# A change to a kernel

A Trainium2 kernel in Tile for eight cores. Each change is traced through the code before it is run; then its result is given, and at the end why.

## The inputs

From the reference program:

~~~python
kernel_name = 'mk_adj_preln_d2_adj_r2_b9e55c'
~~~

The reference program's inputs, by name, type and shape, before any split over the cores:

~~~text
x: bfloat16 [5120, 64]
adj: bfloat16 [5120, 5120]
L0_gnn_W_u: bfloat16 [64, 64]
L0_gnn_diag_u: bfloat16 [2048]
L0_gnn_par_u: bfloat16 [2]
L0_gnn_W_i: bfloat16 [64, 64]
L0_gnn_diag_i: bfloat16 [3072]
L0_gnn_par_i: bfloat16 [2]
L0_gnn_ln_gamma: bfloat16 [64]
L0_gnn_ln_beta: bfloat16 [64]
L1_gnn_W: bfloat16 [64, 128]
~~~

## The kernel

This version passes the check below.

~~~python
import concourse.bass as bass
from concourse import mybir
from concourse.masks import make_identity
BF = mybir.dt.bfloat16
F32 = mybir.dt.float32
ALU = mybir.AluOpType
ACTF = mybir.ActivationFunctionType
AX = mybir.AxisListType
GROUPS = [list(range(8))]
P = 128
NT = 40
EPS = 1e-5
LAT = {("PE", "PE"): 0.0, ("DVE", "DVE"): 0.13, ("ACT", "ACT"): 0.05}
class Plan:
    def __init__(self):
        self.ops = []
    def op(self, engs, deps, fn, prio=0.0, ready=0.0, banks=None, frees=None):
        o = dict(engs=engs, deps=[d for d in deps if d is not None], fn=fn, prio=prio, ready=ready,
                 banks=banks, frees=frees, i=len(self.ops))
        self.ops.append(o)
        return o
    def run(self, banks):
        free = {"PE": 0.0, "DVE": 0.0, "ACT": 0.0}
        pool = {b: 0.0 for b in banks}
        left = list(self.ops)
        while left:
            best = None
            for o in left:
                if any("end" not in d for d in o["deps"]):
                    continue
                if o["banks"] and not any(x in pool for x in o["banks"]):
                    continue
                mine = None
                for eng, dur in o["engs"]:
                    t = max([o["ready"]] + [d["end"] + LAT.get((d["eng"], eng), 0.18 if eng != "NET" else 0.0)
                                            for d in o["deps"]])
                    if o["banks"]:
                        t = max(t, min(pool[x] for x in o["banks"] if x in pool))
                    t = max(t, free.get(eng, 0.0))
                    if mine is None or t + dur < mine[3] + mine[4]:
                        mine = ((t, o["prio"], o["i"]), o, eng, t, dur)
                if best is None or mine[0] < best[0]:
                    best = mine
            _, o, eng, t, dur = best
            o["eng"], o["start"], o["end"] = eng, t, t + dur
            if eng in free:
                free[eng] = t + dur
            if o["banks"]:
                b = min((x for x in o["banks"] if x in pool), key=pool.get)
                del pool[b]
                o["bank"] = b
            if o["frees"]:
                pool[o["frees"]["bank"]] = t + dur + 0.18
            left.remove(o)
        for o in sorted(self.ops, key=lambda o: o["start"]):
            o["fn"](o)
def input_shard_spec():
    mesh = ("core_a", "core_b", "hbm")
    return {"adj": (None, mesh), "x": (mesh, None)}
def kernel(tc, ins, outs):
    nc = tc.nc
    adj, x, out = ins["adj"], ins["x"], outs[0]
    ET = mybir.EngineType
    with (
        tc.sbuf_pool(name="sb", bufs=1) as sb,
        tc.sbuf_pool(name="wk", bufs=3) as wk,
        tc.psum_pool(name="ps", bufs=1) as ps,
    ):
        def bank(i, shape, dt, name):
            return ps.tile(shape, dt, offset=i * 2048, name=name)
        pl = Plan()
        V, S, T_ = nc.vector, nc.scalar, nc.tensor
        dep = mybir.DependencyInfo(mybir.DependencyClass.Sync, mybir.DependencyReason.DATA)
        xo = sb.tile([P, 5, 64], BF, name="xo")
        nc.sync.dma_start(out=xo[:], in_=x.rearrange("(k p) f -> p k f", p=P))
        nat = sb.tile([P, 8, 5, 640], BF, name="nat")
        nv = nat[:].rearrange("p s b (k m) -> p (s b) k m", k=5)
        src = adj.rearrange("(s k p) n -> p s k n", s=8, p=P)
        def load(j, n=1):
            return nc.sync.dma_start(out=nat[:, j // 5, j % 5:j % 5 + n], in_=src[:, j // 5, j % 5:j % 5 + n])
        NE = 13
        par = sb.tile([P, 2], BF, name="par")
        nc.gpsimd.dma_start(out=par[0:64], in_=ins["L0_gnn_par_u"][:].partition_broadcast(64))
        nc.gpsimd.dma_start(out=par[64:128], in_=ins["L0_gnn_par_i"][:].partition_broadcast(64))
        S.preload_act_table(ACTF.Sqrt)
        idb = sb.tile([P, P], BF, name="idb")
        make_identity(nc, idb[:])
        wui = sb.tile([P, 64], BF, name="wui")
        dg = sb.tile([NT, P], BF, name="dg")
        load(0, 3)
        nc.sync.dma_start(out=wui[0:64], in_=ins["L0_gnn_W_u"][:, :])
        nc.sync.dma_start(out=wui[64:128], in_=ins["L0_gnn_W_i"][:, :])
        load(3, 2)
        nc.sync.dma_start(out=dg[0:16], in_=ins["L0_gnn_diag_u"].rearrange("(j p) -> j p", p=P))
        nc.sync.dma_start(out=dg[16:40], in_=ins["L0_gnn_diag_i"].rearrange("(j p) -> j p", p=P))
        load(5, 2)
        load(7)
        for j in range(8, NE):
            load(j)
        w1 = sb.tile([64, P], BF, name="w1")
        nc.gpsimd.dma_start(out=w1[:], in_=ins["L1_gnn_W"][:, :])
        gam = sb.tile([P, 64], BF, name="gam")
        nc.gpsimd.dma_start(out=gam[:], in_=ins["L0_gnn_ln_gamma"][:].partition_broadcast(P))
        bet = sb.tile([P, 64], BF, name="bet")
        nc.gpsimd.dma_start(out=bet[:], in_=ins["L0_gnn_ln_beta"][:].partition_broadcast(P))
        w1t = sb.tile([P, P], BF, name="w1t")
        nc.gpsimd.memset(w1t[:], 0.0)
        tb = sb.tile([P, 5, 65], BF, name="tb")
        nc.gpsimd.memset(tb[:, :, 64:65], 1.0)
        u = sb.tile([P, 5, P], BF, name="u")
        nc.gpsimd.memset(u[:], 0.0)
        epst = sb.tile([P, 1], F32, name="epst")
        V.memset(epst[:], EPS)
        adjT = sb.tile([P, NT, 5, P], BF, name="adjT")
        eall = sb.tile([P, 8, 5, 64], BF, name="eall")
        rcv1 = [sb.tile([P, 8, 65], BF, name=f"rcv1_{b}") for b in range(5)]
        rcv2 = [sb.tile([P, 8, 64], BF, name=f"rcv2_{b}") for b in range(5)]
        fin = [sb.tile([32, 8, 4, 64], BF, name=f"fin_{b}") for b in range(5)]
        bufs = [eall, *rcv1, *rcv2, *fin]
        with (
            tc.manual_schedule(engines={ET.PE, ET.DVE, ET.Activation, ET.SP}),
            tc.collective(replica_groups=GROUPS, shared_outs=[t[:] for t in bufs], sems=17) as cc,
        ):
            def send(dst, srct, sem, **kw):
                inc = cc.remote_dma_broadcast_einops(dst, srct, remote_sem=cc.sems[sem], **kw)
                cc.wait_inc(cc.sems[sem], inc, acquire=[dst])
            def dve(dur, deps, fn, **kw):
                return pl.op([("DVE", dur)], deps, lambda o: fn(), **kw)
            def act(dur, deps, fn, **kw):
                return pl.op([("ACT", dur)], deps, lambda o: fn(), **kw)
            def pe(dur, deps, fn, **kw):
                return pl.op([("PE", dur)], deps, lambda o: fn(), **kw)
            def net(dur, deps, fn, **kw):
                return pl.op([("NET", dur)], deps, lambda o: fn(), **kw)
            def bc(ap):
                return ap.unsqueeze(2).to_broadcast([P, 5, 64])
            zero = sb.tile([P, 512], BF, name="zero")
            V.memset(zero[:], 0.0)
            pid = V.partition_id()
            wu = bank(5, [P, 512], F32, "wu")
            for _ in range(9):
                T_.matmul(wu[:], lhsT=zero[:, 0:P], rhs=zero[:], start=True, stop=True)
            pp = sb.tile([P, 1], F32, name="pp")
            wf = sb.tile([P, 64], F32, name="wf")
            wsum = sb.tile([P, 2], F32, name="wsum")
            wc = sb.tile([P, 64], BF, name="wc")
            w_1 = act(0.35, [], lambda: S.activation(wf[:], wui[:], ACTF.Copy, accum_out=wsum[:, 0:1]), ready=4.1, prio=-8)
            w_2 = act(0.2, [w_1], lambda: S.mul(wsum[:, 1:2], wsum[:, 0:1], -1.0 / 64), prio=-8)
            w_3 = act(0.25, [w_2], lambda: S.activation(wf[:], wf[:], ACTF.Identity, bias=wsum[:, 1:2]), prio=-8)
            w_0 = dve(0.07, [], lambda: V.tensor_mul(pp[:], par[:, 0:1], par[:, 1:2]), ready=5.2, prio=-7)
            w_4 = act(0.25, [w_3, w_0], lambda: S.activation(wc[:], wf[:], ACTF.Copy, scale=pp[:]), prio=-8)
            setup = bank(0, [P, 1024], BF, "setup")
            mu = sb.tile([P, 5, 1], F32, name="mu")
            mo = sb.tile([P, 2, 5], F32, name="mo")
            mask = sb.tile([P, 2, NT], F32, name="mask")
            V.memset(mask[:], 0.0)
            V.memset(mask[:, 0, 0:16], 1.0)
            V.memset(mask[:, 1, 16:40], 1.0)
            V.tensor_copy(mo[:], mask[:, :, bass.ds(pid * 5, 5)])
            d_0 = None
            d_1 = pe(0.06, [], lambda: T_.transpose(setup[:, 0:NT], dg[:], idb[0:NT, 0:NT]), ready=5.3, prio=-9)
            d_2 = dve(0.1, [d_1], lambda: V.tensor_copy(mu[:], setup[:, bass.ds(pid * 5, 5)].unsqueeze(2)), prio=-9)
            bs = sb.tile([P, 5, 6], F32, name="bs")
            mv = sb.tile([P, 5, 2], F32, name="mv")
            sd = sb.tile([P, 5], F32, name="sd")
            r0 = sb.tile([P, 5], F32, name="r0")
            xm = sb.tile([P, 5, 64], F32, name="xm")
            rm = sb.tile([P, 2, 5], F32, name="rm")
            hd = sb.tile([P, 5, 2, 64], BF, name="hd")
            ego = sb.tile([P, 5, 64], F32, name="ego")
            em0 = sb.tile([P, 5], F32, name="em0")
            egoc = sb.tile([P, 5, 64], F32, name="egoc")
            def f_bs():
                for k in range(5):
                    V.bn_stats(bs[:, k, :], xo[:, k, :])
            def f_ba():
                for k in range(5):
                    V.bn_aggr(mv[:, k, :], bs[:, k, :])
            l_1 = dve(0.65, [], f_bs, ready=2.3, prio=-9)
            l_2 = dve(0.4, [l_1], f_ba, prio=-9)
            l_3 = act(0.2, [l_2], lambda: S.activation(sd[:], mv[:, :, 1], ACTF.Sqrt, bias=epst[:]), prio=-9)
            l_4 = dve(0.4, [l_2], lambda: V.tensor_sub(xm[:], xo[:], bc(mv[:, :, 0])), prio=-9)
            l_5 = dve(0.1, [l_3], lambda: V.reciprocal(r0[:], sd[:]), prio=-9)
            l_6 = dve(0.1, [l_5, d_0], lambda: V.tensor_mul(
                rm[:], mo[:], r0[:].unsqueeze(1).to_broadcast([P, 2, 5])), prio=-9)
            HK = ((0, 3), (3, 5))
            def f_hd(h, t):
                a, b = HK[h]
                V.scalar_tensor_tensor(hd[:, a:b, t, :], xm[:, a:b], 0.0,
                                       rm[:, t, a:b].unsqueeze(2).to_broadcast([P, b - a, 64]), ALU.max, ALU.mult)
            l_7 = [[dve(0.27 - 0.07 * h, [l_6, l_4], lambda h=h, t=t: f_hd(h, t), prio=-9) for t in range(2)]
                   for h in range(2)]
            l_8 = dve(0.4, [l_5, l_4, *l_7[1]], lambda: V.scalar_tensor_tensor(
                ego[:], xm[:], 0.0, bc(r0[:]), ALU.max, ALU.mult), prio=-5)
            l_9 = dve(0.4, [l_8], lambda: V.reduce_sum(em0[:], ego[:], AX.X), prio=-5)
            l_10 = dve(0.4, [l_9], lambda: V.scalar_tensor_tensor(
                egoc[:], bc(em0[:]), -1.0 / 64, ego[:], ALU.mult, ALU.add), prio=-5)
            eTs = sb.tile([P, 5, P], BF, name="eTs")
            et = sb.tile([P, 5, 64], F32, name="et")
            eo = [sb.tile([P, b - a, 64], BF, name=f"eo{a}") for a, b in HK]
            ep = {}
            def f_eT(h):
                a, b = HK[h]
                ep["T", h] = bank(7 - 6 * h, [P, b - a, P], BF, f"eT{h}")
                for k in range(a, b):
                    T_.transpose(ep["T", h][:, k - a, :], hd[:, k].rearrange("p t f -> p (t f)"), idb[:])
            def f_eTs(h):
                a, b = HK[h]
                (V.tensor_copy if h else S.copy)(eTs[:, a:b], ep["T", h][:])
            def f_em(h):
                a, b = HK[h]
                ep["e", h] = bank(h, [P, b - a, 64], F32, f"em{h}")
                for k in range(a, b):
                    T_.matmul(ep["e", h][:, k - a, :], lhsT=eTs[:, k, :], rhs=wc[:], start=(k == a), stop=True,
                              skip_group_check=True)
            def f_mu(h):
                a, b = HK[h]
                V.tensor_mul(et[:, a:b], ep["e", h][:], mu[:, a:b].to_broadcast([P, b - a, 64]))
            def f_eo(h):
                a, b = HK[h]
                ep["i", h] = V.tensor_add(eo[h][:], et[:, a:b], egoc[:, a:b])
            def f_eg(h):
                a, b = HK[h]
                send(eall[:, :, a:b, :], eo[h][:], 15 + h, repeat="R p k f -> S p R k f")
                if h:
                    for j in range(NE, NT):
                        ld = load(j)
                        if j == NE:
                            tc.add_manual_dep(ld.ins, ep["i", 1].ins.name, dep,
                                              reason="the gather takes the DMA engines first")
            e_5 = []
            for h in range(2):
                n = 3 - h
                e_1 = pe(0.06 * n, l_7[h], lambda h=h: f_eT(h), prio=-9)
                e_2 = (dve if h else act)(0.3, [e_1], lambda h=h: f_eTs(h), prio=-9)
                e_3 = pe(0.03 * n, [e_2, w_4, d_2], lambda h=h: f_em(h), prio=-9)
                e_4 = dve(0.07 + 0.07 * n, [e_3, d_2], lambda h=h: f_mu(h), prio=-9)
                e_4 = dve(0.07 + 0.07 * n, [e_4, l_10], lambda h=h: f_eo(h), prio=-9)
                e_5.append(net(1.9 + 0.5 * h, [e_4], lambda h=h: f_eg(h)))
            ta = bank(6, [P, 5, 64], F32, "ta")
            def arrive(j):
                return (4.4, 4.4, 4.4, 5.1, 5.1, 6.1, 6.1, 6.6)[j] if j < 8 else 6.6 + 0.497 * (j - 7) + (1.9 if j >= NE else 0.0)
            ptile = {}
            def f_t(o, j):
                pt = ptile[j] = bank(o["bank"], [P, 5, P], BF, f"pt{j}")
                for k in range(5):
                    T_.transpose(pt[:, k, :], nv[:, j, k, :], idb[:])
            def f_tc(o, j):
                if o["eng"] == "DVE":
                    V.tensor_copy(adjT[:, j], ptile[j][:])
                else:
                    S.copy(adjT[:, j], ptile[j][:])
            na = [0]
            def f_a(j):
                for k in range(5):
                    T_.matmul(ta[:, k, :], lhsT=nv[:, j, k, :], rhs=eall[:, j // 5, j % 5, :],
                              start=(na[0] == 0 and k == 0), stop=(na[0] == NT - 1), skip_group_check=True)
                na[0] += 1
            evac, a_ops = {}, []
            for j in range(NT):
                t_op = pl.op([("PE", 0.31)], [], lambda o, j=j: f_t(o, j), ready=arrive(j),
                             banks=(3, 5) if j % 5 == 4 else (2, 3, 4, 5), prio=103.5 if j % 5 == 4 else 50)
                evac[j] = pl.op([("DVE", 0.4), ("ACT", 0.58)], [t_op], lambda o, j=j: f_tc(o, j), prio=-3, frees=t_op)
                a_ops.append(pe(0.16, [e_5[1 if j % 5 > 2 else 0]], lambda j=j: f_a(j), ready=arrive(j), prio=20))
            base = sb.tile([P, 5, 64], F32, name="base")
            def f_base():
                nc.gpsimd.tensor_add(base[:], ego[:], xo[:])
                nc.gpsimd.tensor_add(base[:], base[:], bet[:].unsqueeze(1).to_broadcast([P, 5, 64]))
            def f_w1():
                eT = ep["w"] = bank(7, [P, 1, P], BF, "w1T")
                T_.transpose(eT[0:64, 0, 0:64], w1[:, 0:64], idb[0:64, 0:64])
                T_.transpose(eT[0:64, 0, 64:128], w1[:, 64:128], idb[0:64, 0:64])
            net(0.0, [l_8, e_5[1]], f_base)
            q_1 = pe(0.1, [e_5[1]], f_w1, prio=15)
            q_2 = act(0.2, [q_1], lambda: S.copy(w1t[0:64, :], ep["w"][0:64, 0, :]), prio=12)
            t_1 = [act(0.34, a_ops, lambda: S.copy(tb[:, :, 0:64], ta[:]), prio=-5)]
            x2 = sb.tile([P, 5, 64], F32, name="x2")
            y0 = sb.tile([P, 5, 64], F32, name="y0")
            deg = sb.tile([P, 5], F32, name="deg")
            rdeg = sb.tile([P, 5], F32, name="rdeg")
            g = sb.tile([P, 5, 64], BF, name="g")
            y = sb.tile([P, 5, 64], BF, name="y")
            hps, hss = {}, {}
            def f_b(b, s):
                half, q = divmod(s, 4)
                if q == 0:
                    hps[b, half] = bank((7, 6, 4)[(2 * b + half) % 3], [P, 4, 65], F32, f"hp{b}_{half}")
                for k in range(5):
                    T_.matmul(hps[b, half][:, q, :], lhsT=adjT[:, 5 * s + b, k, :], rhs=tb[:, k, :],
                              start=(q == 0 and k == 0), stop=(k == 4), skip_group_check=True)
            def f_hs(o, b, half):
                if half == 0:
                    hss[b] = sb.tile([P, 8, 65], BF, name=f"hs{b}")
                (V.tensor_copy if o["eng"] == "DVE" else S.copy)(hss[b][:, 4 * half:4 * half + 4, :], hps[b, half][:])
            def f_bsend(b):
                send(rcv1[b][:], hss[b][:], b, rearrange="R p S f -> S p R f")
            bn, b_units, b_evac = {}, [], {}
            for b in range(5):
                units = []
                for s in range(8):
                    d = [*t_1, evac[5 * s + b], *units[-1:]]
                    n = 2 * b + s // 4
                    if n >= 3:
                        d.append(b_evac[divmod(n - 3, 2)])
                    units.append(pe(0.165, d, lambda b=b, s=s: f_b(b, s), prio=100 + b))
                    if s % 4 == 3:
                        b_evac[b, s // 4] = pl.op([("DVE", 0.34)] if (b, s) == (4, 3) else [("ACT", 0.28)], units[-4:],
                                                  lambda o, b=b, half=s // 4: f_hs(o, b, half), prio=-4)
                bn[b] = net(1.25, [b_evac[b, 0], b_evac[b, 1]], lambda b=b: f_bsend(b))
                b_units += units
            cbs, sts, uss, zs, pair = {}, {}, {}, {}, {}
            def f_r(b):
                if b < 3:
                    pair[b] = bank(b, [P, 2, 256], F32, f"cb{b}")
                cb = cbs[b] = pair[b % 3][:, b // 3, :]
                sts[b] = sb.tile([P, 24], F32, name=f"st{b}")
                zs[b] = sb.tile([P, 64], F32, name=f"z{b}")
                uss[b] = sb.tile([P, P], BF, name=f"us{b}")
                for s in range(8):
                    T_.matmul(cb[:, 0:65], lhsT=idb[:], rhs=rcv1[b][:, s, :], start=(s == 0), stop=(s == 7))
            def f_sq(b):
                junk = wk.tile([P, 64], F32, name="junk")
                S.activation(junk[:], cbs[b][:, 0:64], ACTF.Square, accum_out=sts[b][:, 0:1])
            def f_sd(b):
                S.activation(sts[b][:, 1:2], sts[b][:, 0:1], ACTF.Sqrt, bias=epst[:], scale=1.0 / 64)
            def f_z(b):
                V.scalar_tensor_tensor(zs[b][:], cbs[b][:, 0:64], sts[b][:, 2:3], gam[:], ALU.mult, ALU.mult)
            def f_x2(b):
                V.tensor_add(x2[:, b], zs[b][:], base[:, b])
            def f_sd2(b):
                S.activation(sts[b][:, 12:13], sts[b][:, 11:12], ACTF.Sqrt, bias=epst[:])
            def f_u(b):
                V.tensor_scalar(u[:, b, 0:64], x2[:, b], sts[b][:, 10:11], 0.0, ALU.subtract, ALU.max)
            def f_uT(b):
                T_.transpose(cbs[b][:, 0:64].bitcast(BF), u[:, b], idb[:])
            def f_us(b):
                V.tensor_copy(uss[b][:], cbs[b][:, 0:64].bitcast(BF))
            def f_g(b):
                T_.matmul(cbs[b][:, 65:193], lhsT=uss[b][:], rhs=w1t[:], start=True, stop=True)
            def f_gs(b):
                V.tensor_scalar(g[:, b], cbs[b][:, 129:193], sts[b][:, 13:14], None, ALU.mult)
            def f_y0(b):
                V.scalar_tensor_tensor(y0[:, b], cbs[b][:, 65:129], sts[b][:, 13:14], x2[:, b], ALU.mult, ALU.add)
            def f_rd(b):
                S.activation(deg[:, b:b + 1], cbs[b][:, 64:65], ACTF.Copy, bias=1.0)
            gs, done = {}, {}
            for b in range(5):
                b_ = (0, 1, 2, 3, -1)[b]
                r = pe(0.27, [bn[b]], lambda b=b: f_r(b), prio=b_)
                a1 = act(0.2, [r], lambda b=b: f_sq(b), prio=b_)
                a2 = act(0.2, [a1], lambda b=b: f_sd(b), prio=b_)
                a3 = dve(0.07, [a2], lambda b=b: V.reciprocal(sts[b][:, 2:3], sts[b][:, 1:2]), prio=b_)
                a4 = dve(0.2, [a3], lambda b=b: f_z(b), prio=b_)
                a5 = dve(0.14, [a4], lambda b=b: f_x2(b), prio=b_)
                a6 = dve(0.13, [a5], lambda b=b: V.bn_stats(sts[b][:, 4:10], x2[:, b]), prio=b_)
                a7 = dve(0.07, [a6], lambda b=b: V.bn_aggr(sts[b][:, 10:12], sts[b][:, 4:10]), prio=b_)
                a8 = act(0.2, [a7], lambda b=b: f_sd2(b), prio=b_)
                a9 = dve(0.16, [a7], lambda b=b: f_u(b), prio=b_)
                a10 = pe(0.07, [a9], lambda b=b: f_uT(b), prio=b_)
                a11 = dve(0.13, [a10], lambda b=b: f_us(b), prio=b_)
                a12 = dve(0.07, [a8], lambda b=b: V.reciprocal(sts[b][:, 13:14], sts[b][:, 12:13]), prio=b_)
                a13 = pe(0.07, [a11, q_2], lambda b=b: f_g(b), prio=b_)
                gs[b] = dve(0.19, [a13, a12], lambda b=b: f_gs(b), prio=b_)
                a16 = act(0.2, [r], lambda b=b: f_rd(b), prio=40 + b)
                done[b] = [gs[b], a16]
            for b in range(5):
                done[b].append(dve(0.2, [gs[4]], lambda b=b: f_y0(b), prio=30 + b))
            rd = dve(0.1, [d[1] for d in done.values()], lambda: V.reciprocal(rdeg[:], deg[:]), prio=50)
            acc, nss = {}, {}
            def f_c(b, k, s):
                if b not in acc:
                    acc[b] = bank(3 + b, [P, 8, 64], F32, f"acc{b}")
                T_.matmul(acc[b][:, s, :], lhsT=adjT[:, 5 * s + b, k, :], rhs=g[:, k, :],
                          start=(s == 0 and k == 0), stop=(k == 4), skip_group_check=True)
            def f_ns(b):
                (V.tensor_copy if b % 2 else S.copy)(nss[b][:], acc[b][:])
            def f_csend(b):
                send(rcv2[b][:], nss[b][:], 5 + b, rearrange="R p S f -> S p R f")
            order = [(b, k) for k in range(3) for b in range(5)] + [(0, 3), (1, 3), (2, 3), (0, 4), (1, 4), (2, 4)]
            order += [(3, 3), (3, 4), (4, 3), (4, 4)]
            c_units = {b: [] for b in range(5)}
            for n, (b, k) in enumerate(order):
                prev = c_units[b][-8:]
                for s in range(8):
                    d = [gs[k], *([prev[s]] if k else [*b_units, *b_evac.values()])]
                    c_units[b].append(pe(0.033, d, lambda b=b, k=k, s=s: f_c(b, k, s), prio=200 + n))
            ov = out.rearrange("(r k q a) f -> k q r (a f)", r=8, k=5, a=4)
            for b in range(5):
                nss[b] = sb.tile([P, 8, 64], BF, name=f"ns{b}")
            nrs = {}
            def f_nr(b):
                nrs[b] = cbs[b][:, 0:64]
                for s in range(8):
                    T_.matmul(nrs[b], lhsT=idb[:], rhs=rcv2[b][:, s, :], start=(s == 0), stop=(s == 7))
            def f_y(b):
                V.scalar_tensor_tensor(y[:, b], nrs[b], rdeg[:, b:b + 1], y0[:, b], ALU.mult, ALU.add)
            def f_out(b):
                send(fin[b][:], y[:, b], 10 + b, repeat="R (q a) f -> S q R a f", sizes={"q": 32, "a": 4})
                nc.sync.dma_start(out=ov[b], in_=fin[b][:].rearrange("q r a f -> q r (a f)"))
            ys = {}
            for b in range(5):
                e1 = (dve if b % 2 else act)(0.55, c_units[b], lambda b=b: f_ns(b), prio=-3)
                n1 = net(1.25, [e1], lambda b=b: f_csend(b))
                n2 = pe(0.27, [n1, *done[b], rd],
                        lambda b=b: f_nr(b), prio=10 + b)
                ys[b] = [dve(0.2, [n2], lambda b=b: f_y(b), prio=-2)]
                net(1.25, ys[b], lambda b=b: f_out(b))
            pl.run([2, 3, 4, 5])
~~~

## The check

Each version is built for the chip and then run in the instruction-level simulator with its race detector on. The run must end, and the outputs must be finite and agree with the reference within bounds. A version can fail by a data race, a semaphore race, a deadlock, NaN or inf, wrong values, a read of memory that it has not written, or a refusal by the build. The simulator fills memory that was never written with NaN and refuses most reads of bytes that still belong to an earlier tile. Tile gives a tile its slot at its first write; tiles of one tag take their slots in the order in which the code first writes them, while other ready work may be reordered; a deadlock over slots is found when the kernel is built. The race detector takes semaphore waits and drains, with what follows from them, as order. Queue order serves between TensorE's matmuls and transposes, except in the row-tile case below; on another engine it does not order a compute instruction's write after an earlier compute instruction's read, whatever the distance. It also counts as data races, when nothing orders them, two engines on one PSUM bank and 32-partition quadrant, reads included; two matmuls from different row tiles of one tiling mode into one bank and quadrant; and two Pool instructions in which different Q7 cores both read or both write the same 16 partitions, the cores being counted from each operand's start partition. A wait on an engine's compute instruction covers its earlier compute instructions. Most reads of SBUF or PSUM bytes last written under another tensor's name are refused, padding included.

## Change 1, to the kernel above

~~~diff
--- before.py
+++ after.py
@@ -78,21 +78,23 @@
         src = adj.rearrange("(s k p) n -> p s k n", s=8, p=P)
         def load(j, n=1):
             return nc.sync.dma_start(out=nat[:, j // 5, j % 5:j % 5 + n], in_=src[:, j // 5, j % 5:j % 5 + n])
-        NE = 13
+        NE = 10
+        dg = sb.tile([NT, P], BF, name="dg")
+        S.dma_start(out=dg[0:16], in_=ins["L0_gnn_diag_u"].rearrange("(j p) -> j p", p=P))
+        S.dma_start(out=dg[16:40], in_=ins["L0_gnn_diag_i"].rearrange("(j p) -> j p", p=P))
         par = sb.tile([P, 2], BF, name="par")
-        nc.gpsimd.dma_start(out=par[0:64], in_=ins["L0_gnn_par_u"][:].partition_broadcast(64))
-        nc.gpsimd.dma_start(out=par[64:128], in_=ins["L0_gnn_par_i"][:].partition_broadcast(64))
+        S.dma_start(out=par[0:64], in_=ins["L0_gnn_par_u"][:].partition_broadcast(64))
+        S.dma_start(out=par[64:128], in_=ins["L0_gnn_par_i"][:].partition_broadcast(64))
         S.preload_act_table(ACTF.Sqrt)
         idb = sb.tile([P, P], BF, name="idb")
         make_identity(nc, idb[:])
         wui = sb.tile([P, 64], BF, name="wui")
-        dg = sb.tile([NT, P], BF, name="dg")
+        cen = sb.tile([64, 64], BF, name="cen")
+        nc.gpsimd.tensor_scalar(cen[:], idb[0:64, 0:64], 1.0 / 64, None, ALU.subtract)
         load(0, 3)
         nc.sync.dma_start(out=wui[0:64], in_=ins["L0_gnn_W_u"][:, :])
         nc.sync.dma_start(out=wui[64:128], in_=ins["L0_gnn_W_i"][:, :])
         load(3, 2)
-        nc.sync.dma_start(out=dg[0:16], in_=ins["L0_gnn_diag_u"].rearrange("(j p) -> j p", p=P))
-        nc.sync.dma_start(out=dg[16:40], in_=ins["L0_gnn_diag_i"].rearrange("(j p) -> j p", p=P))
         load(5, 2)
         load(7)
         for j in range(8, NE):
@@ -138,7 +140,10 @@
             V.memset(zero[:], 0.0)
             pid = V.partition_id()
             wu = bank(5, [P, 512], F32, "wu")
-            for _ in range(9):
+            setup = bank(0, [P, 1024], BF, "setup")
+            for n in range(9):
+                if n == 6:
+                    T_.transpose(setup[:, 0:NT], dg[:], idb[0:NT, 0:NT])
                 T_.matmul(wu[:], lhsT=zero[:, 0:P], rhs=zero[:], start=True, stop=True)
             pp = sb.tile([P, 1], F32, name="pp")
             wf = sb.tile([P, 64], F32, name="wf")
@@ -147,78 +152,85 @@
             w_1 = act(0.35, [], lambda: S.activation(wf[:], wui[:], ACTF.Copy, accum_out=wsum[:, 0:1]), ready=4.1, prio=-8)
             w_2 = act(0.2, [w_1], lambda: S.mul(wsum[:, 1:2], wsum[:, 0:1], -1.0 / 64), prio=-8)
             w_3 = act(0.25, [w_2], lambda: S.activation(wf[:], wf[:], ACTF.Identity, bias=wsum[:, 1:2]), prio=-8)
-            w_0 = dve(0.07, [], lambda: V.tensor_mul(pp[:], par[:, 0:1], par[:, 1:2]), ready=5.2, prio=-7)
+            w_0 = act(0.1, [], lambda: S.activation(pp[:], par[:, 0:1], ACTF.Copy, scale=par[:, 1:2]), ready=3.6, prio=-8)
             w_4 = act(0.25, [w_3, w_0], lambda: S.activation(wc[:], wf[:], ACTF.Copy, scale=pp[:]), prio=-8)
-            setup = bank(0, [P, 1024], BF, "setup")
-            mu = sb.tile([P, 5, 1], F32, name="mu")
-            mo = sb.tile([P, 2, 5], F32, name="mo")
             mask = sb.tile([P, 2, NT], F32, name="mask")
             V.memset(mask[:], 0.0)
             V.memset(mask[:, 0, 0:16], 1.0)
             V.memset(mask[:, 1, 16:40], 1.0)
-            V.tensor_copy(mo[:], mask[:, :, bass.ds(pid * 5, 5)])
-            d_0 = None
-            d_1 = pe(0.06, [], lambda: T_.transpose(setup[:, 0:NT], dg[:], idb[0:NT, 0:NT]), ready=5.3, prio=-9)
-            d_2 = dve(0.1, [d_1], lambda: V.tensor_copy(mu[:], setup[:, bass.ds(pid * 5, 5)].unsqueeze(2)), prio=-9)
+            mo = sb.tile([P, 3, 5], F32, name="mo")
+            V.memset(mo[:], 1.0)
+            V.tensor_copy(mo[:, 0:2, :], mask[:, :, bass.ds(pid * 5, 5)])
+            mud = sb.tile([P, 5], F32, name="mud")
+            d_1 = dve(0.07, [], lambda: V.tensor_copy(mud[:], setup[:, bass.ds(pid * 5, 5)]), ready=3.5, prio=-8)
+            d_2 = dve(0.07, [d_1], lambda: V.tensor_mul(
+                mo[:, 0:2, :], mo[:, 0:2, :], mud[:].unsqueeze(1).to_broadcast([P, 2, 5])), prio=-8)
+            HK = ((0, 3), (3, 5))
             bs = sb.tile([P, 5, 6], F32, name="bs")
-            mv = sb.tile([P, 5, 2], F32, name="mv")
-            sd = sb.tile([P, 5], F32, name="sd")
-            r0 = sb.tile([P, 5], F32, name="r0")
-            xm = sb.tile([P, 5, 64], F32, name="xm")
-            rm = sb.tile([P, 2, 5], F32, name="rm")
-            hd = sb.tile([P, 5, 2, 64], BF, name="hd")
+            mv = [sb.tile([P, b - a, 2], F32, name=f"mv{a}") for a, b in HK]
+            sd = [sb.tile([P, b - a], F32, name=f"sd{a}") for a, b in HK]
+            r0 = [sb.tile([P, b - a], F32, name=f"r0{a}") for a, b in HK]
+            xm = [sb.tile([P, b - a, 64], F32, name=f"xm{a}") for a, b in HK]
+            rm = [sb.tile([P, 3, b - a], F32, name=f"rm{a}") for a, b in HK]
+            hd = [sb.tile([P, b - a, 3, 64], BF, name=f"hd{a}") for a, b in HK]
             ego = sb.tile([P, 5, 64], F32, name="ego")
-            em0 = sb.tile([P, 5], F32, name="em0")
-            egoc = sb.tile([P, 5, 64], F32, name="egoc")
-            def f_bs():
-                for k in range(5):
+            def f_bs(h):
+                for k in range(*HK[h]):
                     V.bn_stats(bs[:, k, :], xo[:, k, :])
-            def f_ba():
-                for k in range(5):
-                    V.bn_aggr(mv[:, k, :], bs[:, k, :])
-            l_1 = dve(0.65, [], f_bs, ready=2.3, prio=-9)
-            l_2 = dve(0.4, [l_1], f_ba, prio=-9)
-            l_3 = act(0.2, [l_2], lambda: S.activation(sd[:], mv[:, :, 1], ACTF.Sqrt, bias=epst[:]), prio=-9)
-            l_4 = dve(0.4, [l_2], lambda: V.tensor_sub(xm[:], xo[:], bc(mv[:, :, 0])), prio=-9)
-            l_5 = dve(0.1, [l_3], lambda: V.reciprocal(r0[:], sd[:]), prio=-9)
-            l_6 = dve(0.1, [l_5, d_0], lambda: V.tensor_mul(
-                rm[:], mo[:], r0[:].unsqueeze(1).to_broadcast([P, 2, 5])), prio=-9)
-            HK = ((0, 3), (3, 5))
+            def f_ba(h):
+                for k in range(*HK[h]):
+                    V.bn_aggr(mv[h][:, k - HK[h][0], :], bs[:, k, :])
+            def f_xm(h):
+                a, b = HK[h]
+                V.tensor_sub(xm[h][:], xo[:, a:b], mv[h][:, :, 0:1].to_broadcast([P, b - a, 64]))
+            def f_rm(h):
+                a, b = HK[h]
+                V.tensor_mul(rm[h][:], mo[:, :, a:b], r0[h][:].unsqueeze(1).to_broadcast([P, 3, b - a]))
             def f_hd(h, t):
-                a, b = HK[h]
-                V.scalar_tensor_tensor(hd[:, a:b, t, :], xm[:, a:b], 0.0,
-                                       rm[:, t, a:b].unsqueeze(2).to_broadcast([P, b - a, 64]), ALU.max, ALU.mult)
-            l_7 = [[dve(0.27 - 0.07 * h, [l_6, l_4], lambda h=h, t=t: f_hd(h, t), prio=-9) for t in range(2)]
-                   for h in range(2)]
-            l_8 = dve(0.4, [l_5, l_4, *l_7[1]], lambda: V.scalar_tensor_tensor(
-                ego[:], xm[:], 0.0, bc(r0[:]), ALU.max, ALU.mult), prio=-5)
-            l_9 = dve(0.4, [l_8], lambda: V.reduce_sum(em0[:], ego[:], AX.X), prio=-5)
-            l_10 = dve(0.4, [l_9], lambda: V.scalar_tensor_tensor(
-                egoc[:], bc(em0[:]), -1.0 / 64, ego[:], ALU.mult, ALU.add), prio=-5)
-            eTs = sb.tile([P, 5, P], BF, name="eTs")
-            et = sb.tile([P, 5, 64], F32, name="et")
+                n = HK[h][1] - HK[h][0]
+                V.scalar_tensor_tensor(hd[h][:, :, t, :], xm[h][:], 0.0,
+                                       rm[h][:, t, :].unsqueeze(2).to_broadcast([P, n, 64]), ALU.max, ALU.mult)
+            def f_ego(h):
+                a, b = HK[h]
+                V.scalar_tensor_tensor(ego[:, a:b], xm[h][:], 0.0,
+                                       r0[h][:].unsqueeze(2).to_broadcast([P, b - a, 64]), ALU.max, ALU.mult)
+            l_2, l_7 = [], []
+            for h in range(2):
+                n = 3 - h
+                l_1 = dve(0.135 * n, [], lambda h=h: f_bs(h), ready=2.4, prio=-9)
+                l_2.append(dve(0.075 * n, [l_1], lambda h=h: f_ba(h), prio=-9))
+            for h in range(2):
+                n = 3 - h
+                p_ = -9 + 0.1 * h
+                l_3 = act(0.19, [l_2[h]], lambda h=h: S.activation(sd[h][:], mv[h][:, :, 1], ACTF.Sqrt, bias=epst[:]), prio=p_)
+                l_4 = dve(0.07 + 0.06 * n, [l_2[h]], lambda h=h: f_xm(h), prio=p_)
+                l_5 = dve(0.07, [l_3], lambda h=h: V.reciprocal(r0[h][:], sd[h][:]), prio=p_)
+                l_6 = dve(0.07, [l_5, d_2], lambda h=h: f_rm(h), prio=p_)
+                l_7.append([dve(0.07 + 0.066 * n, [l_6, l_4], lambda h=h, t=t: f_hd(h, t), prio=p_) for t in range(3)])
+            l_8 = [dve(0.07 + 0.066 * (3 - h), [l_7[1][2]], lambda h=h: f_ego(h), ready=7.0, prio=30) for h in range(2)]
+            eTs = sb.tile([P, 5, 2, P], BF, name="eTs")
             eo = [sb.tile([P, b - a, 64], BF, name=f"eo{a}") for a, b in HK]
             ep = {}
-            def f_eT(h):
-                a, b = HK[h]
-                ep["T", h] = bank(7 - 6 * h, [P, b - a, P], BF, f"eT{h}")
-                for k in range(a, b):
-                    T_.transpose(ep["T", h][:, k - a, :], hd[:, k].rearrange("p t f -> p (t f)"), idb[:])
-            def f_eTs(h):
-                a, b = HK[h]
-                (V.tensor_copy if h else S.copy)(eTs[:, a:b], ep["T", h][:])
+            def f_eT(h, t):
+                a, b = HK[h]
+                m = 64 if t else P
+                pt = ep["T", h, t] = bank(((7, 6), (1, 5))[h][t], [m, b - a, P], BF, f"eT{h}{t}")
+                for k in range(b - a):
+                    T_.transpose(pt[:, k, :], hd[h][:, k, 2, :] if t else hd[h][:, k, 0:2, :].rearrange("p t f -> p (t f)"),
+                                 idb[:])
+            def f_eTs(h, t):
+                a, b = HK[h]
+                (V.tensor_copy if t != h else S.copy)(eTs[0:64 if t else P, a:b, t, :], ep["T", h, t][:])
             def f_em(h):
                 a, b = HK[h]
                 ep["e", h] = bank(h, [P, b - a, 64], F32, f"em{h}")
                 for k in range(a, b):
-                    T_.matmul(ep["e", h][:, k - a, :], lhsT=eTs[:, k, :], rhs=wc[:], start=(k == a), stop=True,
+                    T_.matmul(ep["e", h][:, k - a, :], lhsT=eTs[:, k, 0, :], rhs=wc[:], start=(k == a), stop=False,
                               skip_group_check=True)
-            def f_mu(h):
-                a, b = HK[h]
-                V.tensor_mul(et[:, a:b], ep["e", h][:], mu[:, a:b].to_broadcast([P, b - a, 64]))
+                    T_.matmul(ep["e", h][:, k - a, :], lhsT=eTs[0:64, k, 1, :], rhs=cen[:], start=False, stop=True,
+                              skip_group_check=True)
             def f_eo(h):
-                a, b = HK[h]
-                ep["i", h] = V.tensor_add(eo[h][:], et[:, a:b], egoc[:, a:b])
+                ep["i", h] = (V.tensor_copy if h else S.copy)(eo[h][:], ep["e", h][:])
             def f_eg(h):
                 a, b = HK[h]
                 send(eall[:, :, a:b, :], eo[h][:], 15 + h, repeat="R p k f -> S p R k f")
@@ -231,15 +243,17 @@
             e_5 = []
             for h in range(2):
                 n = 3 - h
-                e_1 = pe(0.06 * n, l_7[h], lambda h=h: f_eT(h), prio=-9)
-                e_2 = (dve if h else act)(0.3, [e_1], lambda h=h: f_eTs(h), prio=-9)
-                e_3 = pe(0.03 * n, [e_2, w_4, d_2], lambda h=h: f_em(h), prio=-9)
-                e_4 = dve(0.07 + 0.07 * n, [e_3, d_2], lambda h=h: f_mu(h), prio=-9)
-                e_4 = dve(0.07 + 0.07 * n, [e_4, l_10], lambda h=h: f_eo(h), prio=-9)
-                e_5.append(net(1.9 + 0.5 * h, [e_4], lambda h=h: f_eg(h)))
+                p_ = -9 + 0.1 * h
+                e_2 = []
+                for t in range(2):
+                    e_1 = pe(0.06 * n, [*l_7[h][:2], l_7[h][2 if t else 1]], lambda h=h, t=t: f_eT(h, t), prio=p_)
+                    e_2.append((dve if t != h else act)(0.3, [e_1], lambda h=h, t=t: f_eTs(h, t), prio=p_))
+                e_3 = pe(0.07 * n, [*e_2, w_4], lambda h=h: f_em(h), prio=p_)
+                e_4 = (dve if h else act)(0.28, [e_3], lambda h=h: f_eo(h), prio=p_)
+                e_5.append(net(2.0 + 0.5 * h, [e_4], lambda h=h: f_eg(h)))
             ta = bank(6, [P, 5, 64], F32, "ta")
             def arrive(j):
-                return (4.4, 4.4, 4.4, 5.1, 5.1, 6.1, 6.1, 6.6)[j] if j < 8 else 6.6 + 0.497 * (j - 7) + (1.9 if j >= NE else 0.0)
+                return (4.4, 4.4, 4.4, 5.0, 5.0, 6.0, 6.0, 6.5)[j] if j < 8 else 6.6 + 0.497 * (j - 7) + (1.9 if j >= NE else 0.0)
             ptile = {}
             def f_t(o, j):
                 pt = ptile[j] = bank(o["bank"], [P, 5, P], BF, f"pt{j}")
@@ -260,7 +274,7 @@
             for j in range(NT):
                 t_op = pl.op([("PE", 0.31)], [], lambda o, j=j: f_t(o, j), ready=arrive(j),
                              banks=(3, 5) if j % 5 == 4 else (2, 3, 4, 5), prio=103.5 if j % 5 == 4 else 50)
-                evac[j] = pl.op([("DVE", 0.4), ("ACT", 0.58)], [t_op], lambda o, j=j: f_tc(o, j), prio=-3, frees=t_op)
+                evac[j] = pl.op([("DVE", 0.4), ("ACT", 0.58)], [t_op], lambda o, j=j: f_tc(o, j), prio=-3, frees=t_op, ready=6.0)
                 a_ops.append(pe(0.16, [e_5[1 if j % 5 > 2 else 0]], lambda j=j: f_a(j), ready=arrive(j), prio=20))
             base = sb.tile([P, 5, 64], F32, name="base")
             def f_base():
@@ -270,7 +284,7 @@
                 eT = ep["w"] = bank(7, [P, 1, P], BF, "w1T")
                 T_.transpose(eT[0:64, 0, 0:64], w1[:, 0:64], idb[0:64, 0:64])
                 T_.transpose(eT[0:64, 0, 64:128], w1[:, 64:128], idb[0:64, 0:64])
-            net(0.0, [l_8, e_5[1]], f_base)
+            net(0.0, [*l_8, e_5[1]], f_base)
             q_1 = pe(0.1, [e_5[1]], f_w1, prio=15)
             q_2 = act(0.2, [q_1], lambda: S.copy(w1t[0:64, :], ep["w"][0:64, 0, :]), prio=12)
             t_1 = [act(0.34, a_ops, lambda: S.copy(tb[:, :, 0:64], ta[:]), prio=-5)]
~~~

### Trace

1. The hunks in order.
 - `NE` goes from 13 to 10. The `dg` and `par` loads move to the ACT queue. New `cen` [64,64] BF is written by Pool from `idb`.
 - The `setup` tile (bank 0) moves ahead of the warm-up loop and its transpose into it, at `n == 6`.
 - `w_0` moves to ACT with `scale=par[:, 1:2]`.
 - `mo` becomes [P,3,5] and is multiplied by `mud`. The statistics tiles split into halves 3 and 2. `hd[h]` gains a third slice; `egoc`, `et` and `mu` go.
 - `eTs` becomes [P,5,2,P]. `f_eT(h, t)` uses banks `((7, 6), (1, 5))[h][t]`. `f_em` adds a K=64 matmul against `cen`; `f_eo` becomes a copy.
 - Plan ops `e_1`..`e_4` are rebuilt, `arrive` is trimmed, each evacuation gains `ready=6.0`, and `l_8` becomes a list.

2. Loads. With `NE = 10`, `load(0,3)`, `load(3,2)`, `load(5,2)`, `load(7)`, then j=8,9 cover 0..9. `range(NE, NT)` covers 10..39, so all 40 slabs are written once. `dg` rows 0:16 and 16:40 are both written before the transpose reads them. Tile adds the waits. Nothing is missing here.

3. `cen`: `idb - 1/64` gives 63/64 on the diagonal and -1/64 elsewhere, both exact in BF16. Pool touches only SBUF, and `cen` is written after `make_identity`. Is Pool program order alone relied on between cores? Tile generates the semaphore for the read of `idb`, and each core reads its own partitions 0..63. This closes.

4. Algebra. Old: `mu * (hd @ wc) + ego - mean(ego)`. New: `mo[:, 0:2]` holds mask times mu and `mo[:, 2]` stays 1.0 from `V.memset(mo[:], 1.0)`. Then `hd` slices 0,1 carry mu and slice 2 is `ego`, and `ego @ cen` is `ego` minus its mean. The product with `rm` comes after `ALU.max`, so a negative mu does no harm. The values agree up to one more BF16 rounding.

5. `f_em`: K=128 with `start=(k == a)`, then K=64 with `start=False`, into the same 64 columns. For k=a the first clears the bank's bits and writes, and the second adds. For later k the bits of its columns are clear, so the K=128 write overwrites and the K=64 write adds, as the Trainium skill's PSUM page states. The K=64 operands `eTs[0:64, k, 1, :]` and `cen` both start at partition 0, and all K=64 matmuls share one row tile. This closes.

6. `scale=par[:, 1:2]` is a BF16 pointer on ACT. The Trainium skill allows a [128,1] pointer operand for the scale and does not say a dtype for ScalarE. This stays a small uncertainty.

7. Bank 0: `setup` is read by `d_1`; `em0` is written by `e_3`, which follows `l_6`, `d_2` and `d_1`. Ordered. Bank 6: `ta` is first written after `e_5[0]`, later than `e_2` has read `eT01`. Ordered. Bank 7 and bank 1: `w1T` follows `e_5[1]`, and `em1` follows the read of `eT10`. Ordered.

8. Bank 5: `eT11` is placed there, yet `pl.run([2, 3, 4, 5])` also hands bank 5 to the `pt` tiles, and the `e_1` ops carry no `banks=`. Can a `pt` be live in bank 5 when `f_eT(1, 1)` is emitted? The planner has to be run by hand.

9. DVE start times: `l_1` h0 2.40-2.805, `l_1` h1 to 3.075, `l_2` h0 to 3.30, `l_2` h1 to 3.45, `l_4` h0 to 3.70, `l_4` h1 to 3.89, `l_5` h0 to 3.96, `d_1` to 4.03, `l_5` h1 4.04-4.11, `d_2` 4.16-4.23, `l_6` 4.36-4.43 and 4.43-4.50. Then `l_7[0]` ends at 4.828, 5.096, 5.364, and `l_7[1]` at 5.566, 5.768, 5.970.

10. PE: j=0 at 4.40 (bank 2), j=1 at 4.71 (bank 3), j=2 at 5.02-5.33 (bank 4). `e_1(0,0)` is ready at 5.096+0.18=5.276 and runs 5.33-5.51. At 5.51, j=3 (arrived 5.0) may start at 5.51, while `e_1(0,1)` can start only at 5.544. The earlier start wins, so j=3 runs 5.51-5.82 and takes the one bank left, bank 5. `e_1(0,1)` then runs 5.82-6.00, `e_1(1,0)` 6.00-6.12, and `e_1(1,1)` is ready at 5.970+0.18=6.15 and runs 6.15-6.27.

11. Has `pt3` been evacuated by 6.15? Evacuations carry `ready=6.0`. At 6.0 evac 0 takes DVE (ends 6.40), and evac 1 takes ACT (5.99 free, ends 6.58), both ahead of evac 3 by index at equal priority. Evac 3 cannot begin before 6.40 on DVE or 6.58 on ACT. So `f_eT(1, 1)` is emitted with `pt3` still unread in bank 5. The margin does not matter: any gap on PE between 5.0 and 6.15 lets j=3 in, and `ready=6.0` keeps banks 2 to 4 taken until then.

12. What follows? `eT11` needs bank 5 at its first write, and Tile releases `pt3` only after all its accessors, evac 3 among them. ACT continues: `e_2(1,1)` (t == h, so ACT) is ready at 6.27+0.18=6.45 and starts at 6.58 with priority -8.9 against -3. DVE runs `e_2(0,1)` 6.40-6.70 and `e_2(1,0)` 6.70-7.00. Evac 2 then takes DVE at 7.00, and evac 3 compares DVE 7.40+0.40 with ACT 6.88+0.58, so it takes ACT, at the earliest 6.88.

13. The manual schedule fixes engine order. On ACT, `e_2(1,1)`, which reads `eT11`, stands before evac 3. `eT11`'s transposes on PE wait for the release of `pt3`; that release waits for evac 3; evac 3 stands behind `e_2(1,1)`; and `e_2(1,1)` waits for `eT11`. The circle is closed. If evac 3 fell on DVE instead, it would not sit behind a reader of `eT11` there at once, but the computed placement is ACT.

14. Could it show otherwise? If a fixed `offset=` were granted without waiting for the release, evac 3 would read bytes last written under `eT11`'s name, which is refused as a stale read. Tile's release and slot rule makes the cycle the likelier first symptom.

15. Weighing: the loads, `cen`, the algebra, the accumulation flags and banks 0, 1, 6, 7 hold. The BF16 scale is a minor doubt. The certain fault is bank 5, owned by both the planner's pool and `eT11`, with `pt3` live across it. The forecast is a deadlock over that bank found at build, with a refused read of another tile's bytes as the second possibility.

Verdict before the run: it deadlocks (chance of passing: 4 in 100).

### Result

The version deadlocked.

~~~text
concourse.bass_interp.DeadlockException: Deadlock detected!
Tile eT11_292 (needed by I-293, InstMatmult from kernel.py::219) is waiting for a slot of tag 'offset=10240 bytes=2048 bufs=1 align_bytes=32' of pool 'ps' (bufs=1); all of that tag's slots are held by pt3_274.
If the tiles on a line above must be live at the same time, raise bufs= for their tag or give some of them another tag.
If tiles on the same bytes must be live at the same time, give one of them other bytes, for example with offset= or a larger ring window.
Core 0, ins I-294, InstMatmult from kernel.py::219 deadlocked waiting for instruction I-293, InstMatmult from kernel.py::219 to start in instruction I-294
Core 0, ins I-296, InstTensorCopy from kernel.py::223 deadlocked waiting for instruction I-293, InstMatmult from kernel.py::219 to complete in instruction I-296
Core 0, ins I-296, InstTensorCopy from kernel.py::223 deadlocked waiting for instruction I-294, InstMatmult from kernel.py::219 to complete in instruction I-296
Core 0, ins I-298, InstMatmult from kernel.py::261 deadlocked waiting for instruction I-294, InstMatmult from kernel.py::219 to start in instruction I-298
Core 0, ins I-299, InstMatmult from kernel.py::261 deadlocked waiting for instruction I-298, InstMatmult from kernel.py::261 to start in instruction I-299
Core 0, ins I-300, InstMatmult from kernel.py::261 deadlocked waiting for instruction I-299, InstMatmult from kernel.py::261 to start in instruction I-300
Core 0, ins I-301, InstMatmult from kernel.py::261 deadlocked waiting for instruction I-299, InstMatmult from concourse/kernel
~~~

## Trying a fix

Steps 8 to 13 found it: I-293, writing eT11_292, waits for offset=10240, bank 5, held by pt3_274. `bank(((7, 6), (1, 5))[h][t]` set it off. The repair needs a bank outside the planner's pool; bank 7 is emptied first, by ACT's earlier copy of `eT00`.

~~~diff
--- before.py
+++ after.py
@@ -215,5 +215,5 @@
                 a, b = HK[h]
                 m = 64 if t else P
-                pt = ep["T", h, t] = bank(((7, 6), (1, 5))[h][t], [m, b - a, P], BF, f"eT{h}{t}")
+                pt = ep["T", h, t] = bank(((7, 6), (1, 7))[h][t], [m, b - a, P], BF, f"eT{h}{t}")
                 for k in range(b - a):
                     T_.transpose(pt[:, k, :], hd[h][:, k, 2, :] if t else hd[h][:, k, 0:2, :].rearrange("p t f -> p (t f)"),
~~~

`eT11` now waits only for the copy of `eT00`, planned at 5.69 on ACT against 6.15 for the transposes, so no evacuation stands in the circle. `w1T` follows `e_5[1]`, hence the copy of `eT11`. The planner's times do not change. What remains is a fault the deadlock hid, such as the BF16 scale or the added K=64 matmuls; both read as sound, so passing is likely. Chance of passing: 85 in 100.

The patched version stopped with an error in the simulator.

~~~text
concourse.bass_interp.WorkerFailure: Worker process crashed during simulation: 1 (exit code 1), 2 (exit code 1), 3 (exit code 1), 4 (exit code 1), 5 (exit code 1), 6 (exit code 1), 7 (exit code 1), 8 (exit code 1)
Worker 1 raised AssertionError: InstActivation's scale access pattern must be float32, not bfloat16
(The other workers' errors are in this exception's `raised`, and on stderr.)
~~~

### A second try, on top of the first

The run shows the first fault gone: the build finds no deadlock over bank 5, and another fault that it hid now shows. Worker 1 asserts that the scale access pattern of InstActivation must be float32, not bfloat16; eight workers exited, and the other errors are not printed. `par` is a BF tile, and change 1 wrote `w_0` with `scale=par[:, 1:2]`, the doubt of step 6. The other tensor scale, `pp[:]` in `w_4`, is F32, and every tensor bias, from `wsum`, `epst`, is F32 too. A repair that keeps the tensor scale on ACT has to give `w_0` an F32 factor. Copying `par[:, 1:2]` into an F32 tile on ACT first keeps the product off VectorE, as the change intended; restoring `V.tensor_mul` would undo that.

~~~diff
--- before.py
+++ after.py
@@ -153,5 +153,9 @@
             w_2 = act(0.2, [w_1], lambda: S.mul(wsum[:, 1:2], wsum[:, 0:1], -1.0 / 64), prio=-8)
             w_3 = act(0.25, [w_2], lambda: S.activation(wf[:], wf[:], ACTF.Identity, bias=wsum[:, 1:2]), prio=-8)
-            w_0 = act(0.1, [], lambda: S.activation(pp[:], par[:, 0:1], ACTF.Copy, scale=par[:, 1:2]), ready=3.6, prio=-8)
+            pf = sb.tile([P, 1], F32, name="pf")
+            def f_w0():
+                S.copy(pf[:], par[:, 1:2])
+                S.activation(pp[:], par[:, 0:1], ACTF.Copy, scale=pf[:])
+            w_0 = act(0.2, [], f_w0, ready=3.6, prio=-8)
             w_4 = act(0.25, [w_3, w_0], lambda: S.activation(wc[:], wf[:], ACTF.Copy, scale=pp[:]), prio=-8)
             mask = sb.tile([P, 2, NT], F32, name="mask")
~~~

The scale is now an F32 tile holding the same BF16 value exactly, and Tile orders the read of `pf` after its write. In the plan `w_0` runs 3.86 to 4.06, before `w_1` is ready at 4.1, so the placement of later operations stays. `pf` adds four bytes per partition. The remaining risk is a fault later in the run, in the K=64 matmuls, the dynamic slice of `setup` or the numbers; the trace's checks of these look sound. Chance of passing: 86 in 100.

The patched version passed the check.

The run confirms that bank 7 removes the circle and the F32 copy the refusal; the patched version was not run on a chip. The patch cures both faults, keeps the ACT product and costs one more ACT instruction. Correction: "adds four bytes per partition" counts data alone; an SBUF tile is padded to 32. The first try's "both read as sound" was wrong for the BF16 scale, and its "needs a bank outside the planner's pool" was too strict: reserving bank 5 for `eT11` in the plan is another way. One place could still be firmer: `e_1` reserves no bank, and only planned times put the copy of `eT00` before `f_eT(1, 1)`.

## Why change 1 failed

Two rules decide. From the first message: a tile placed by offset waits until the tile written earlier on its bytes has had its last use, so that use must not itself wait for the new tile, be it through data or through engine order. Here the last use of `pt3` stood on ACT behind the copy of `eT11`. The kernel before the change kept `eT` in banks 7 and 1, outside the planner's four. From the second message: a tensor scale of an ACT activation must be float32. Before the change the product was `V.tensor_mul(pp[:], par[:, 0:1], par[:, 1:2])`, with no activation scale taken from `par`.

On a chip. The build stops while the instructions are being ordered, so no program exists and nothing reaches a chip.

The trace in hindsight. The forecast was right. Steps 8 to 13 decided it; step 10 found j=3 taking bank 5 at 5.51 and step 12 put its evacuation on ACT at 6.88. Their times recount correctly. The result settles step 14: Tile reported the slot wait, and no stale read came first. Step 13's case of the evacuation on DVE was not run. Step 1 is loose about `bs`: it stays a single tile and only its use is split. Step 6's doubt about the BF16 scale was a second fault, which the deadlock hid: the first try's run refused it, and the patched version, with an F32 scale on ACT, passed.

To carry over. When a change puts a tile at a fixed PSUM bank that a hand-written planner also hands out, check that the planner reserves the bank for that tile; if it does not, run the plan to see whether another tile holds the bank at the first write with its last use queued behind something that waits for the new tile. When a product moves to an ACT activation, check the dtype of its scale tile as well.
